# A third one-hot buffer for the held tables, with the id rows moved to a four-slot ring

A Trainium2 kernel in raw Bass, reviewed for correctness before it was run.

## The reference

~~~python
import numpy as np
import jax
import jax.numpy as jnp
def _softmax(x, axis=-1):
    return jax.nn.softmax(x, axis=axis)
def _gelu(x):
    return jax.nn.gelu(x, approximate=True)
def _silu(x):
    return jax.nn.silu(x)
def _sigmoid(x):
    return jax.nn.sigmoid(x)
def _layernorm(x, axis=-1, eps=1e-05):
    m = jnp.mean(x, axis=axis, keepdims=True)
    v = jnp.var(x, axis=axis, keepdims=True)
    return (x - m) / jnp.sqrt(v + eps)
def _scatter_add(tgt, idx, src, axis=0):
    return tgt.at[idx].add(src)
def _segment_sum(src, seg, n):
    return jax.ops.segment_sum(src, seg, n)
kernel_name = 'mk_dlrm_tower_d1_rec_r8_1a6e3d'
def setup_inputs(seed: int=0):
    np.random.seed(seed)
    _w = jnp.asarray
    def _rec_inputs():
        import jax
        import jax.numpy as jnp
        _tk = jax.random.key(seed)
        ids = jnp.stack([jax.random.randint(jax.random.fold_in(_tk, 200 + f), (2048,), 0, v, jnp.int32) for f, v in enumerate([1250, 1250, 1000, 1000, 1000, 1000, 1250, 125000, 12500, 1000, 1250, 12500, 1000, 1250, 12500, 1250, 12500, 1000, 12500, 12500, 12500, 1000, 1250, 1250, 1000, 1000])], axis=1)
        tbl_0 = 0.05 * jax.random.normal(jax.random.fold_in(_tk, 500 + 0), (1250, 128), jnp.float32)
        tbl_1 = 0.05 * jax.random.normal(jax.random.fold_in(_tk, 500 + 1), (1250, 128), jnp.float32)
        tbl_2 = 0.05 * jax.random.normal(jax.random.fold_in(_tk, 500 + 2), (1000, 128), jnp.float32)
        tbl_3 = 0.05 * jax.random.normal(jax.random.fold_in(_tk, 500 + 3), (1000, 128), jnp.float32)
        tbl_4 = 0.05 * jax.random.normal(jax.random.fold_in(_tk, 500 + 4), (1000, 128), jnp.float32)
        tbl_5 = 0.05 * jax.random.normal(jax.random.fold_in(_tk, 500 + 5), (1000, 128), jnp.float32)
        tbl_6 = 0.05 * jax.random.normal(jax.random.fold_in(_tk, 500 + 6), (1250, 128), jnp.float32)
        tbl_7 = 0.05 * jax.random.normal(jax.random.fold_in(_tk, 500 + 7), (125000, 128), jnp.float32)
        tbl_8 = 0.05 * jax.random.normal(jax.random.fold_in(_tk, 500 + 8), (12500, 128), jnp.float32)
        tbl_9 = 0.05 * jax.random.normal(jax.random.fold_in(_tk, 500 + 9), (1000, 128), jnp.float32)
        tbl_10 = 0.05 * jax.random.normal(jax.random.fold_in(_tk, 500 + 10), (1250, 128), jnp.float32)
        tbl_11 = 0.05 * jax.random.normal(jax.random.fold_in(_tk, 500 + 11), (12500, 128), jnp.float32)
        tbl_12 = 0.05 * jax.random.normal(jax.random.fold_in(_tk, 500 + 12), (1000, 128), jnp.float32)
        tbl_13 = 0.05 * jax.random.normal(jax.random.fold_in(_tk, 500 + 13), (1250, 128), jnp.float32)
        tbl_14 = 0.05 * jax.random.normal(jax.random.fold_in(_tk, 500 + 14), (12500, 128), jnp.float32)
        tbl_15 = 0.05 * jax.random.normal(jax.random.fold_in(_tk, 500 + 15), (1250, 128), jnp.float32)
        tbl_16 = 0.05 * jax.random.normal(jax.random.fold_in(_tk, 500 + 16), (12500, 128), jnp.float32)
        tbl_17 = 0.05 * jax.random.normal(jax.random.fold_in(_tk, 500 + 17), (1000, 128), jnp.float32)
        tbl_18 = 0.05 * jax.random.normal(jax.random.fold_in(_tk, 500 + 18), (12500, 128), jnp.float32)
        tbl_19 = 0.05 * jax.random.normal(jax.random.fold_in(_tk, 500 + 19), (12500, 128), jnp.float32)
        tbl_20 = 0.05 * jax.random.normal(jax.random.fold_in(_tk, 500 + 20), (12500, 128), jnp.float32)
        tbl_21 = 0.05 * jax.random.normal(jax.random.fold_in(_tk, 500 + 21), (1000, 128), jnp.float32)
        tbl_22 = 0.05 * jax.random.normal(jax.random.fold_in(_tk, 500 + 22), (1250, 128), jnp.float32)
        tbl_23 = 0.05 * jax.random.normal(jax.random.fold_in(_tk, 500 + 23), (1250, 128), jnp.float32)
        tbl_24 = 0.05 * jax.random.normal(jax.random.fold_in(_tk, 500 + 24), (1000, 128), jnp.float32)
        tbl_25 = 0.05 * jax.random.normal(jax.random.fold_in(_tk, 500 + 25), (1000, 128), jnp.float32)
        _rk = jax.random.fold_in(_tk, 7)
        r_dense_x = -0.000514642 + 1.00011 * jax.random.normal(jax.random.fold_in(_rk, 101), (2048, 128), jnp.float32)
        W_top1 = 0.0456912 * jax.random.normal(jax.random.fold_in(_tk, 801), (479, 512), jnp.float32)
        W_top2 = 0.0441942 * jax.random.normal(jax.random.fold_in(_tk, 802), (512, 256), jnp.float32)
        W_top3 = 0.0625 * jax.random.normal(jax.random.fold_in(_tk, 803), (256, 1), jnp.float32)
        b_top1 = jnp.zeros((512,), jnp.float32)
        b_top2 = jnp.zeros((256,), jnp.float32)
        return (r_dense_x, ids, tbl_0, tbl_1, tbl_2, tbl_3, tbl_4, tbl_5, tbl_6, tbl_7, tbl_8, tbl_9, tbl_10, tbl_11, tbl_12, tbl_13, tbl_14, tbl_15, tbl_16, tbl_17, tbl_18, tbl_19, tbl_20, tbl_21, tbl_22, tbl_23, tbl_24, tbl_25, W_top1, b_top1, W_top2, b_top2, W_top3)
    r_dense_x, ids, tbl_0, tbl_1, tbl_2, tbl_3, tbl_4, tbl_5, tbl_6, tbl_7, tbl_8, tbl_9, tbl_10, tbl_11, tbl_12, tbl_13, tbl_14, tbl_15, tbl_16, tbl_17, tbl_18, tbl_19, tbl_20, tbl_21, tbl_22, tbl_23, tbl_24, tbl_25, W_top1, b_top1, W_top2, b_top2, W_top3 = _rec_inputs()
    def _L0_rec_setup():
        import jax, jax.numpy as jnp
        import numpy as np
        F = 26
        D = 128
        B = 2048
        _TRIU_I, _TRIU_J = np.triu_indices(F + 1, k=1)
        _TRIU_I = jnp.asarray(_TRIU_I)
        _TRIU_J = jnp.asarray(_TRIU_J)
        key = jax.random.key(seed)
        k1, k2 = jax.random.split(key)
        sparse_x = jax.random.normal(k1, (B, F, D), dtype=jnp.float32)
        dense_x = jax.random.normal(k2, (B, D), dtype=jnp.float32)
        return {'sparse_x': sparse_x, 'dense_x': dense_x}
    _L0_rec_all = _L0_rec_setup()
    _L0_rec_in = {k: v for k, v in _L0_rec_all.items() if k in ()}
    del _L0_rec_all
    return {'r_dense_x': r_dense_x, 'ids': ids, 'tbl_0': tbl_0, 'tbl_1': tbl_1, 'tbl_2': tbl_2, 'tbl_3': tbl_3, 'tbl_4': tbl_4, 'tbl_5': tbl_5, 'tbl_6': tbl_6, 'tbl_7': tbl_7, 'tbl_8': tbl_8, 'tbl_9': tbl_9, 'tbl_10': tbl_10, 'tbl_11': tbl_11, 'tbl_12': tbl_12, 'tbl_13': tbl_13, 'tbl_14': tbl_14, 'tbl_15': tbl_15, 'tbl_16': tbl_16, 'tbl_17': tbl_17, 'tbl_18': tbl_18, 'tbl_19': tbl_19, 'tbl_20': tbl_20, 'tbl_21': tbl_21, 'tbl_22': tbl_22, 'tbl_23': tbl_23, 'tbl_24': tbl_24, 'tbl_25': tbl_25, 'W_top1': W_top1, 'b_top1': b_top1, 'W_top2': W_top2, 'b_top2': b_top2, 'W_top3': W_top3}
def reference(r_dense_x, ids, tbl_0, tbl_1, tbl_2, tbl_3, tbl_4, tbl_5, tbl_6, tbl_7, tbl_8, tbl_9, tbl_10, tbl_11, tbl_12, tbl_13, tbl_14, tbl_15, tbl_16, tbl_17, tbl_18, tbl_19, tbl_20, tbl_21, tbl_22, tbl_23, tbl_24, tbl_25, W_top1, b_top1, W_top2, b_top2, W_top3):
    import jax
    import jax.numpy as jnp
    def _L0_rec_ref(sparse_x, dense_x):
        import jax, jax.numpy as jnp
        import numpy as np
        F = 26
        D = 128
        B = 2048
        _TRIU_I, _TRIU_J = np.triu_indices(F + 1, k=1)
        _TRIU_I = jnp.asarray(_TRIU_I)
        _TRIU_J = jnp.asarray(_TRIU_J)
        combined = jnp.concatenate([sparse_x, dense_x[:, None, :]], axis=1)
        interact = jnp.einsum('bfd,bgd->bfg', combined, combined)
        return interact[:, _TRIU_I, _TRIU_J]
    e = jnp.stack([tbl_0[ids[:, 0]], tbl_1[ids[:, 1]], tbl_2[ids[:, 2]], tbl_3[ids[:, 3]], tbl_4[ids[:, 4]], tbl_5[ids[:, 5]], tbl_6[ids[:, 6]], tbl_7[ids[:, 7]], tbl_8[ids[:, 8]], tbl_9[ids[:, 9]], tbl_10[ids[:, 10]], tbl_11[ids[:, 11]], tbl_12[ids[:, 12]], tbl_13[ids[:, 13]], tbl_14[ids[:, 14]], tbl_15[ids[:, 15]], tbl_16[ids[:, 16]], tbl_17[ids[:, 17]], tbl_18[ids[:, 18]], tbl_19[ids[:, 19]], tbl_20[ids[:, 20]], tbl_21[ids[:, 21]], tbl_22[ids[:, 22]], tbl_23[ids[:, 23]], tbl_24[ids[:, 24]], tbl_25[ids[:, 25]]], axis=1)
    z = _L0_rec_ref(e, r_dense_x)
    z = z.reshape(z.shape[0], -1)
    h = jnp.concatenate([z, r_dense_x], axis=1)
    h = jnp.maximum(h @ W_top1 + b_top1, 0.0)
    h = jnp.maximum(h @ W_top2 + b_top2, 0.0)
    y = h @ W_top3
    return y
_drawn_inputs = setup_inputs
def setup_inputs(seed=0):
    import zlib
    import numpy as np
    out = dict(_drawn_inputs(seed))
    spreads = {'b_top1': (0.0, 0.1), 'b_top2': (0.0, 0.1)}
    factors = {}
    for name, (base, spread) in spreads.items():
        noise = np.random.default_rng([zlib.crc32(name.encode()), seed]).standard_normal(out[name].shape)
        drawn = base * np.exp(spread * noise) if base else spread * noise
        out[name] = jnp.asarray(drawn.astype(out[name].dtype))
    for name, factor in factors.items():
        out[name] = (out[name] * factor).astype(out[name].dtype)
    return out
~~~

## The kernel before

This version passed the check below.

~~~python
import concourse.bass as bass
from concourse import mybir
from contextlib import ExitStack
import math
def diagonals(features):
    wide = features - 1
    half = wide // 2
    short = (half - 1) // 3
    split = 2 * short + 1
    first = [1, short + 1, split + 1]
    rest = [(half + 1, 0, half), (split, 0, half), (split, half, half)]
    return [[(n * wide, first[c] + n, 0, wide) for n in range(short)] + [(short * wide, *rest[c])] for c in range(3)]
def pairs(features):
    out = []
    for chunk in diagonals(features):
        for _, d, first, rows in chunk:
            for i in range(first, first + rows):
                a, b = i, i + d
                if b >= features:
                    a, b = i + 1, b - features
                out.append((min(a, b), max(a, b)))
    return out
def dlrm_tower_kernel(nc, x_t, ids_g, ids_h, gathered, held, w1, b1, w2, b2, w3, out):
    fp32 = mybir.dt.float32
    f32r = mybir.dt.float32r
    i32 = mybir.dt.int32
    u32 = mybir.dt.uint32
    ALU = mybir.AluOpType
    ACT = mybir.ActivationFunctionType
    UC = x_t.shape[1]
    UNITS, NH = ids_h.shape[0], ids_h.shape[1] // UC
    D = gathered[0].shape[1]
    B = UNITS * UC
    NG = len(gathered)
    F = NG + 1 + NH
    DENSE = NG
    TILE = 128
    UNIT = UC // TILE
    S = 4
    SIDES = 4
    PAIR = S // SIDES
    M = PAIR * F
    SIDE = 128 // SIDES
    FR = F + 1
    ROWS_UP = SIDE * (SIDES - 1) + M + 1
    BANK = 512
    GB = 16
    BATCHES = UC // S // GB
    HALF = BATCHES // UNIT
    GROUPS = UC // S
    PAIRS = F * (F - 1) // 2
    ZC = 3
    ZR = PAIRS // ZC
    CHUNKS = diagonals(F)
    H1, H2 = w1.shape[1], w2.shape[1]
    N1, N2 = H1 // 128, H2 // 128
    HR = held.shape[0]
    HC = held.shape[1] // (NH * D)
    PIECES = 2
    PC = HC // PIECES
    SLOTS = NH
    PER_ROW = 2
    AHEAD = 2
    BANKS = [(f, min(4, NG - f)) for f in range(0, NG, 4)]
    NB = len(BANKS)
    NP = -(-NH // 2)
    RING = 3
    GRING = 2
    assert UNIT == 2 and N1 == 4 and N2 == 2 and NH % 2 == 0
    assert ZC * ZR == PAIRS and HR == 128 and PC * PIECES == HC and NH % PER_ROW == 0 and GB * M <= BANK
    def merged(*spans):
        at = [(start + (end - start) * (n + 0.5) / len(steps), m, n, step)
              for m, (steps, start, end) in enumerate(spans) for n, step in enumerate(steps)]
        return [step for *_, step in sorted(at)]
    HELD_BACK = [("l1", n) for n in range(1, N1)] + [("l2", n) for n in range(N2)]
    def steps(later, last=False):
        rows = [("rows", w) for w in range(UNIT * NB)]
        tables = [("held", o) for o in range(NH)]
        gram = [("gram", b) for b in range(BATCHES)]
        z = [("z", c) for c in range(ZC)] if later else []
        l1 = [("l1", n) for n in range(1 if last else N1)] if later else []
        l2 = [("l2", n) for n in range(N2)] + [("weigh", 0)] if later and not last else []
        l3 = [("l3", 0)] if later and not last else []
        following = [("next hot", (o, q)) for o in range(2) for q in range(PIECES)]
        found = []
        for step in merged((rows[:NB], 0.05, 0.8), (tables, 0, 1), ([("dense", 0)], 0.6, 0.8), (z, 0.58, 0.64),
                           (l1, 0.9 if last else 0.62, 1)):
            found.append(step)
            if step[0] == "held" and step[1] + 2 < NH:
                found += [("hot", (step[1] + 2, q)) for q in range(PIECES)]
        found += merged((rows[NB:], 0, 1), (gram[:HALF], 0.1, 1), (l2, 0, 0.7), (following[:PIECES], 0, 1))
        return found + [("parts", 0)] + merged((gram[HALF:], 0, 1), (l3, 0, 0.1), (following[PIECES:], 0, 1))
    def is_last(j):
        return j == UNITS - 1
    order = steps(False)
    ring = [(kind, k if kind == "rows" else k // 2) for kind, k in order
            if kind == "rows" or (kind == "held" and k % 2 == 0)]
    NE = len(ring)
    place = {bank: e for e, bank in enumerate(ring)}
    copies = [("dense", 0) if kind == "dense" else (kind, k) if kind == "rows" else (kind, k // 2) for kind, k in order
              if kind in ("rows", "dense") or (kind == "held" and k % 2 == 1)]
    def by_vector(kind, k):
        return False
    act_nth = {c: n for n, c in enumerate(c for c in copies if not by_vector(*c))}
    dve_nth = {c: n for n, c in enumerate(c for c in copies if by_vector(*c))}
    NA, NV = len(act_nth), len(dve_nth)
    def products_by_vector(b):
        return False
    GV = sum(products_by_vector(b) for b in range(BATCHES))
    GA = BATCHES - GV
    ctx = ExitStack()
    with ctx:
        placed_at = {}
        def sb(name, shape, dt):
            placed_at[name] = -(-nc.sbuf_base // 32) * 32
            return ctx.enter_context(nc.sbuf_tensor(name, shape, dt))
        def sem(name):
            return ctx.enter_context(nc.semaphore(name))
        gram = sb("gram", [ROWS_UP, PAIR, F, GROUPS], fp32)
        z_h = sb("z_h", [ZR, ZC, UC], f32r)
        z_l = sb("z_l", [ZR, ZC, UC], f32r)
        h1_h = sb("h1_h", [128, N1, UC], f32r)
        h1_x = sb("h1_x", [128, 2, UC], fp32)
        h2 = nc.alloc_sbuf_tensor_at("h2", [128, N2, UC], fp32, offset=placed_at["z_h"])
        y = nc.alloc_sbuf_tensor_at("y", [1, UC], fp32, offset=placed_at["h1_x"])
        def raw_and_low(name, shape, raw_shape=None, raw_name=None):
            low = sb(name, shape, f32r)
            return nc.alloc_sbuf_tensor_at(raw_name or name[:-1] + "raw", raw_shape or shape, fp32,
                                           offset=placed_at[name]), low
        idx = sb("idx", [128, B // TILE, NG], i32)
        emb = sb("emb", [128, UNIT, NG, D], fp32)
        z_raw, h1_l = raw_and_low("h1_l", [128, N1, UC], [ZR, ZC, UC], "z_raw")
        dense = sb("dense", [128, UC], fp32)
        ident = sb("ident", [128, 128], fp32)
        row_ids = sb("row_ids", [HR, HC], i32)
        ids_row = sb("ids_row", [128, SLOTS, UC], i32)
        hot = sb("hot", [HR, 2, HC, UC], f32r)
        late = {}
        late_at = placed_at["hot"]
        for name, shape, dt in (("z_raw", [ZR, ZC, UC], fp32), ("z_h", [ZR, ZC, UC], f32r), ("z_l", [ZR, ZC, UC], f32r),
                                ("den_h", [128, S, GROUPS], f32r), ("den_l", [128, S, GROUPS], f32r),
                                ("weigh", [128, 2, UC], fp32), ("y", [1, UC], fp32)):
            late[name] = nc.alloc_sbuf_tensor_at("late_" + name, shape, dt, offset=late_at)
            late_at += 4 * math.prod(shape[1:])
        assert late_at <= placed_at["hot"] + 4 * 2 * HC * UC
        held_h = sb("held_h", [HR, NH, HC, D], f32r)
        held_raw, held_l = raw_and_low("held_l", [HR, NH, HC, D])
        feat = sb("feat", [128, UC, F], fp32)
        feat_v = feat[:, :, :].rearrange("d b f -> d f b")
        den_h = sb("den_h", [128, S, GROUPS], f32r)
        den_l = sb("den_l", [128, S, GROUPS], f32r)
        w1z_h = sb("w1z_h", [ZR, ZC, H1], f32r)
        w1z_raw, w1z_l = raw_and_low("w1z_l", [ZR, ZC, H1])
        w1d_h = sb("w1d_h", [128, H1], f32r)
        w1d_raw, w1d_l = raw_and_low("w1d_l", [128, H1])
        w2_h = sb("w2_h", [128, N1, H2], f32r)
        w2_raw, w2_l = raw_and_low("w2_l", [128, N1, H2])
        w3_sb = sb("w3_sb", [128, N2], fp32)
        ones = sb("ones", [128, 1], fp32)
        b1_sb = sb("b1_sb", [128, N1], fp32)
        b2_sb = sb("b2_sb", [128, N2], fp32)
        weight_parts = [tuple(w[:, c, :] for w in (w1z_raw, w1z_h, w1z_l)) for c in range(ZC)]
        weight_parts += [tuple(w[:] for w in (w1d_raw, w1d_h, w1d_l))]
        weight_parts += [tuple(w[:, c:c + 2, :] for w in (w2_raw, w2_h, w2_l)) for c in range(0, N1, 2)]
        NW = len(weight_parts)
        products_dram = nc.dram_tensor("products_dram", [2, S, FR, F, GROUPS], fp32)
        def ps(name, shape):
            return ctx.enter_context(nc.psum_tensor(name, shape, fp32))
        ps_feat = ps("ps_feat", [128, RING, BANK])
        ps_gram = ps("ps_gram", [128, GRING, BANK])
        ps_mix = ps("ps_mix", [128, 2, BANK])
        ps_rows = ps("ps_rows", [128, 1, BANK])
        row_nums = ps_rows[0:HR, 0, 0:HC].bitcast(i32)
        first_ids_in = sem("first_ids_in")
        other_ids_in = sem("other_ids_in")
        rows_in = [[sem(f"rows_in{h}_{w}") for w in range(NB)] for h in range(UNIT)]
        ids_row_in = [sem(f"ids_row_in{p}") for p in range(NH // PER_ROW)]
        dense_in = sem("dense_in")
        held_in = [sem(f"held_in{o}") for o in range(NH)]
        weights_in = sem("weights_in")
        small_in = sem("small_in")
        cleared = sem("cleared")
        numbered = sem("numbered")
        rows_numbered = sem("rows_numbered")
        held_high = sem("held_high")
        held_split = sem("held_split")
        w_high = sem("w_high")
        w_split = sem("w_split")
        hot_made = sem("hot_made")
        hot_used = sem("hot_used")
        rows_full = sem("rows_full")
        held_full = sem("held_full")
        act_out = sem("act_out")
        dve_out = sem("dve_out")
        gram_done = sem("gram_done")
        gram_act = sem("gram_act")
        gram_dve = sem("gram_dve")
        gram_stored = sem("gram_stored")
        dense_high = sem("dense_high")
        dense_low = sem("dense_low")
        z_in = [sem(f"z_in{c}") for c in range(ZC)]
        z_high = sem("z_high")
        z_low = sem("z_low")
        l1_done = sem("l1_done")
        h1_full = sem("h1_full")
        h1_high = sem("h1_high")
        h1_low = sem("h1_low")
        l2_done = sem("l2_done")
        h2_made = sem("h2_made")
        first_weighed = sem("first_weighed")
        weighed = sem("weighed")
        l3_done = sem("l3_done")
        y_made = sem("y_made")
        y_out = sem("y_out")
        block = ctx.enter_context(nc.Block())
        def reached(eng, s, value):
            if value > 0:
                eng.wait_ge(s, value)
        def copied_out(eng, i, *bank):
            if bank in dve_nth:
                reached(eng, dve_out, i * NV + dve_nth[bank] + 1)
            else:
                reached(eng, act_out, i * NA + act_nth[bank] + 1)
        last_bank = {("l1", 0): (ps_feat, 0), ("l1", 1): (ps_feat, 1), ("l1", 2): (ps_feat, 2), ("l1", 3): (ps_gram, 0),
                     ("l2", 0): (ps_gram, 1), ("l2", 1): (ps_mix, 1), ("l3", 0): (ps_rows, 0)}
        mix = {("l1", 0): 0, ("l1", 1): 1, ("l1", 2): 0, ("l1", 3): 1, ("l2", 0): 0, ("l2", 1): 1, ("l3", 0): 0}
        def bank_of(j, kind, k):
            bank, slot = last_bank[kind, k] if is_last(j) else (ps_mix, mix[kind, k])
            return bank[:, slot, 0:UC]
        def products_out(eng, nth):
            if nth < 0:
                return
            i, b = nth // BATCHES, nth % BATCHES
            if products_by_vector(b):
                reached(eng, gram_dve, i * GV + sum(products_by_vector(c) for c in range(b + 1)))
            else:
                reached(eng, gram_act, i * GA + sum(not products_by_vector(c) for c in range(b + 1)))
        def products_copy(i, b):
            src = ps_gram[0:ROWS_UP, (i * BATCHES + b) % GRING, 0:GB * M].rearrange("p (g c) -> p c g", g=GB)
            return gram[:, :, :, b * GB:(b + 1) * GB].rearrange("p s j g -> p (s j) g"), src
        def slot_of(i, bank):
            return (i * NE + place[bank]) % RING
        def feature_bank(i, kind, k):
            if kind == "rows":
                h, (first, n) = k // NB, BANKS[k % NB]
                src = ps_feat[:, slot_of(i, (kind, k)), 0:n * TILE].rearrange("d (f b) -> d f b", f=n)
                return src, slice(first, first + n), slice(h * TILE, (h + 1) * TILE)
            if kind == "held":
                src = ps_feat[:, slot_of(i, (kind, k)), 0:2 * UC].rearrange("d (f b) -> d f b", f=2)
                return src, slice(DENSE + 1 + 2 * k, DENSE + 3 + 2 * k), slice(0, UC)
            return dense[:].unsqueeze(1), slice(DENSE, DENSE + 1), slice(0, UC)
        def z_of(j):
            return (late["z_raw"], late["z_h"], late["z_l"]) if is_last(j) else (z_raw, z_h, z_l)
        def dense_of(j):
            return (late["den_h"], late["den_l"]) if is_last(j) else (den_h, den_l)
        def weigh_of(j):
            return late["weigh"] if j == UNITS - 2 else h1_x
        def y_of(j):
            return late["y"] if j == UNITS - 2 else y
        def dense_cols():
            return dense[:].rearrange("d (g s) -> d s g", s=S)
        def load_table(eng, o):
            eng.dma_start(held_raw[:, o, :, :], held[:, o * HC * D:(o + 1) * HC * D].rearrange("p (c d) -> p c d", c=HC)
                          ).then_inc(held_in[o], 16)
        def store_products(eng, i, which):
            for s in which:
                side, within = divmod(s, PAIR)
                row = side * SIDE + within * F
                eng.dma_start(products_dram[i % 2, s, :, :, :], gram[row:row + FR, within, :, :]).then_inc(gram_stored, 16)
        def load_pairs(eng, i, which):
            for c, chunk in enumerate(CHUNKS):
                for p, d, row, rows in chunk[which]:
                    at = (i % 2) * S * FR * F * GROUPS + (row * (F + 1) + d) * GROUPS
                    eng.dma_start(z_of(i)[0][p:p + rows, c, :],
                                  bass.AP(products_dram, at, [[(F + 1) * GROUPS, rows], [FR * F * GROUPS, S], [1, GROUPS]])
                                  ).then_inc(z_in[c], 16)
        @block.sync
        def _(sp):
            def weights():
                for c in range(ZC):
                    sp.dma_start(w1z_raw[:, c, :], w1[c * ZR:(c + 1) * ZR, :]).then_inc(weights_in, 16)
                sp.dma_start(w1d_raw[:], w1[PAIRS:PAIRS + D, :]).then_inc(weights_in, 16)
                sp.dma_start(w2_raw[:], w2.rearrange("(c p) n -> p c n", p=128)).then_inc(weights_in, 16)
                sp.dma_start(w3_sb[:], w3[:, :]).then_inc(small_in, 16)
                sp.dma_start(b1_sb[:], b1[:, :]).then_inc(small_in, 16)
                sp.dma_start(b2_sb[:], b2[:, :]).then_inc(small_in, 16)
            def load_dense(i):
                reached(sp, dense_low, i)
                sp.dma_start(dense[:], x_t[i * D:(i + 1) * D, :]).then_inc(dense_in, 16)
            def load_ids_rows(i, p):
                reached(sp, hot_made, ((i - 1) * NH + (p + 1) * PER_ROW) * PIECES)
                sp.dma_start(ids_row[:, p * PER_ROW:(p + 1) * PER_ROW, :].rearrange("q o b -> q (o b)"),
                             ids_h[i:i + 1, p * PER_ROW * UC:(p + 1) * PER_ROW * UC].to_broadcast([128, PER_ROW * UC])
                             ).then_inc(ids_row_in[p], 16)
            def products_through_dram(i):
                sp.wait_ge(gram_act, (i + 1) * GA)
                reached(sp, gram_dve, (i + 1) * GV)
                store_products(sp, i, range(S // 2) if is_last(i) else range(S))
                sp.wait_ge(gram_stored, (i + 1) * S * 16)
                if is_last(i):
                    sp.wait_ge(hot_used, UNITS * NH)
                else:
                    reached(sp, l2_done, i * N2)
                load_pairs(sp, i, slice(0, 3) if is_last(i) else slice(None))
            def store_y(j):
                sp.wait_ge(y_made, j + 1)
                sp.dma_start(out[:, j * UC:(j + 1) * UC], y_of(j)[:]).then_inc(y_out, 16)
            sp.dma_start(idx[:, 0:UNIT, :], ids_g[:, 0:UNIT, :]).then_inc(first_ids_in, 16)
            load_ids_rows(0, 0)
            sp.wait_ge(held_in[0], 16)
            for o in range(AHEAD, NH):
                if o % PER_ROW == 0:
                    load_ids_rows(0, o // PER_ROW)
                load_table(sp, o)
                if o == AHEAD:
                    sp.dma_start(idx[:, UNIT:, :], ids_g[:, UNIT:, :]).then_inc(other_ids_in, 16)
            load_dense(0)
            for i in range(UNITS):
                if i == 0:
                    weights()
                if not is_last(i):
                    for p in range(NH // PER_ROW):
                        load_ids_rows(i + 1, p)
                    load_dense(i + 1)
                if i > 0 and not is_last(i):
                    store_y(i - 1)
                products_through_dram(i)
            store_y(UNITS - 2)
            store_y(UNITS - 1)
            sp.wait_ge(y_out, 16 * UNITS)
        @block.gpsimd
        def _(pool):
            nc.gpsimd.iota(row_ids[:], pattern=[[1, HC]], base=0, channel_multiplier=HC).then_inc(numbered, 1)
            pool.wait_ge(cleared, 1)
            nc.gpsimd.affine_select(out=ident[:], in_=ident[:], compare_op=ALU.not_equal, fill=1.0, base=0,
                                    pattern=[[-1, 128]], channel_multiplier=1).then_inc(numbered, 1)
            def gather(i):
                for h in range(UNIT):
                    for w, (first, count) in enumerate(BANKS):
                        reached(pool, rows_full, (i - 1) * UNIT * NB + h * NB + w + 1)
                        for f in range(first, first + count):
                            table = gathered[f]
                            pool.indirect_dma_start(
                                emb[:, h, f, :], None, table,
                                bass.IndirectOffsetOnAxis(
                                    ap=idx[:, i * UNIT + h, f:f + 1].bitcast(u32), axis=0),
                            ).then_inc(rows_in[h][w], 16)
            pool.wait_ge(first_ids_in, 16)
            gather(0)
            pool.wait_ge(other_ids_in, 16)
            for i in range(1, UNITS):
                gather(i)
        @block.tensor
        def _(pe):
            def bank_free(i, bank):
                nth = i * NE + place[bank] - RING
                if nth >= 0:
                    copied_out(pe, nth // NE, *ring[nth % NE])
            def rows(i, k):
                h, w = k // NB, k % NB
                first, count = BANKS[w]
                bank_free(i, ("rows", k))
                pe.wait_ge(rows_in[h][w], 16 * count * (i + 1))
                for f in range(count):
                    ins = nc.tensor.transpose(ps_feat[:, slot_of(i, ("rows", k)), f * TILE:(f + 1) * TILE],
                                              emb[:, h, first + f, :], ident[:])
                ins.then_inc(rows_full, 1)
            def table(i, o):
                n = i * NH + o
                if o % 2 == 0:
                    bank_free(i, ("held", o // 2))
                if i == 0:
                    pe.wait_ge(held_split, o + 1)
                dst = ps_feat[:, slot_of(i, ("held", o // 2)), (o % 2) * UC:(o % 2 + 1) * UC]
                for c in range(HC):
                    if c % PC == 0:
                        pe.wait_ge(hot_made, n * PIECES + c // PC + 1)
                    nc.tensor.matmul(dst, held_h[:, o, c, :], hot[:, n % 2, c, :], start=c == 0, stop=False)
                    ins = nc.tensor.matmul(dst, held_l[:, o, c, :], hot[:, n % 2, c, :], start=False, stop=c == HC - 1)
                ins.then_inc(hot_used, 1)
            def products(i, b):
                if b % HALF == 0:
                    h = b // HALF
                    tile = [c for c in copies if c[0] != "rows" or c[1] // NB <= h]
                    for out_of, count, nths in ((act_out, NA, act_nth), (dve_out, NV, dve_nth)):
                        mine = [nths[c] for c in tile if c in nths]
                        if mine:
                            pe.wait_ge(out_of, i * count + max(mine) + 1)
                nth = i * BATCHES + b
                products_out(pe, nth - GRING)
                for g in range(GB):
                    for side in range(SIDES):
                        b0 = (b * GB + g) * S + side * PAIR
                        two = feat[:, b0:b0 + PAIR, :].rearrange("d s f -> d (s f)")
                        ins = nc.tensor.matmul(ps_gram[side * SIDE:side * SIDE + M, nth % GRING, g * M:(g + 1) * M],
                                               two, two, start=True, stop=True)
                ins.then_inc(gram_done, 1)
            def three(w_high, w_low, v_high, v_low):
                return [(w_high, v_high), (w_high, v_low), (w_low, v_high)]
            def l2_terms(k, c):
                n = slice(k * 128, (k + 1) * 128)
                return three(w2_h[:, c, n], w2_l[:, c, n], h1_h[:, c, :], h1_l[:, c, :])
            def l1_chunk(j, k, c):
                n = slice(k * 128, (k + 1) * 128)
                if c == 0:
                    terms = three(w1d_h[:, n], w1d_l[:, n], *(part[:, :, :] for part in dense_of(j)))
                else:
                    terms = three(w1z_h[:, c - 1, n], w1z_l[:, c - 1, n], *(part[:, c - 1, :] for part in z_of(j)[1:]))
                for m, term in enumerate(terms):
                    ins = nc.tensor.matmul(bank_of(j, "l1", k), *term, start=c == 0 and m == 0,
                                           stop=c == ZC and m == 2)
                if c == ZC:
                    ins.then_inc(l1_done, 1)
            def mix_free(j, kind, k):
                if kind == "l1" and k == 0:
                    reached(pe, y_made, j)
                elif kind == "l1" and k == 1:
                    reached(pe, h2_made, j * N2)
                elif kind == "l1":
                    pe.wait_ge(h1_high, j * N1 + k - 1)
                elif kind == "l2":
                    pe.wait_ge(h1_high, j * N1 + 3 + k)
                else:
                    pe.wait_ge(h2_made, j * N2 + 1)
            def later(j, kind, k):
                if not is_last(j):
                    mix_free(j, kind, k)
                if kind == "l1":
                    if k == 0:
                        pe.wait_ge(dense_low, j + 1)
                        pe.wait_ge(w_split, NW)
                    for c in range(ZC + 1):
                        if k == 0 and c > 0:
                            pe.wait_ge(z_low, j * ZC + c)
                        l1_chunk(j, k, c)
                elif kind == "l2":
                    for c in range(N1 - 1):
                        if k == 0:
                            pe.wait_ge(h1_low, j * N1 + c + 1)
                        for m, term in enumerate(l2_terms(k, c)):
                            nc.tensor.matmul(bank_of(j, "l2", k), *term, start=c == 0 and m == 0, stop=False)
                    if k == N2 - 1:
                        pe.wait_ge(h1_low, (j + 1) * N1)
                        for other in range(N2):
                            for m, term in enumerate(l2_terms(other, N1 - 1)):
                                ins = nc.tensor.matmul(bank_of(j, "l2", other), *term, start=False, stop=m == 2)
                            ins.then_inc(l2_done, 1)
                elif kind == "l3" and is_last(j):
                    o = bank_of(j, kind, k)
                    for c in range(N2):
                        pe.wait_ge(h2_made, j * N2 + c + 1)
                        ins = nc.tensor.matmul(o[0:1, :], w3_sb[:, c:c + 1], h2[:, c, :], start=c == 0, stop=c == N2 - 1)
                    ins.then_inc(l3_done, 1)
                elif kind == "l3":
                    pe.wait_ge(weighed, j + 1)
                    nc.tensor.matmul(bank_of(j, kind, k)[0:1, :], ones[:], weigh_of(j)[:, 1, :], start=True, stop=True
                                     ).then_inc(l3_done, 1)
            def unit(i):
                for kind, k in steps(i > 0, is_last(i)):
                    if kind == "rows":
                        rows(i, k)
                    elif kind == "held":
                        table(i, k)
                    elif kind == "gram":
                        products(i, k)
                    elif kind in ("l1", "l2", "l3"):
                        later(i - 1, kind, k)
            pe.wait_ge(numbered, 2)
            pe.wait_ge(cleared, 3)
            unit(0)
            pe.wait_ge(small_in, 48)
            for i in range(1, UNITS):
                unit(i)
            j = UNITS - 1
            for kind, k in HELD_BACK:
                later(j - 1, kind, k)
            products_out(pe, (j + 1) * BATCHES - 1)
            products_out(pe, (j + 1) * BATCHES - 2)
            pe.wait_ge(dense_low, j + 1)
            for n in range(N1):
                l1_chunk(j, n, 0)
            for n in range(N1):
                for c in range(ZC):
                    if n == 0:
                        pe.wait_ge(z_low, j * ZC + c + 1)
                    l1_chunk(j, n, c + 1)
            later(j - 1, "l3", 0)
            pe.wait_ge(h2_made, j * N2)
            for n in range(N2):
                later(j, "l2", n)
            later(j, "l3", 0)
        @block.scalar
        def _(act):
            def table_high(o):
                act.wait_ge(held_in[o], 16)
                nc.scalar.copy(held_h[:, o, :, :], held_raw[:, o, :, :]).then_inc(held_high, 1)
            def weights_high(n):
                if n == 0:
                    act.wait_ge(weights_in, 16 * (ZC + 2))
                raw, high, _ = weight_parts[n]
                nc.scalar.copy(high, raw).then_inc(w_high, 1)
            def features(i, kind, k):
                if (kind, k) not in act_nth:
                    return
                if kind == "dense":
                    act.wait_ge(dense_in, 16 * (i + 1))
                    reached(act, gram_done, i * BATCHES)
                elif kind == "rows":
                    act.wait_ge(rows_full, i * UNIT * NB + k + 1)
                else:
                    act.wait_ge(hot_used, i * NH + 2 * k + 2)
                src, f, b = feature_bank(i, kind, k)
                nc.scalar.copy(feat_v[:, f, b], src).then_inc(act_out, 1)
            def dense_part(i):
                if is_last(i):
                    act.wait_ge(hot_used, UNITS * NH)
                else:
                    reached(act, l1_done, i * N1)
                nc.scalar.copy(dense_of(i)[0][:], dense_cols()).then_inc(dense_high, 1)
            def products(i, b):
                if products_by_vector(b):
                    return
                if b < 2:
                    reached(act, gram_stored, i * S * 16)
                act.wait_ge(gram_done, i * BATCHES + b + 1)
                nc.scalar.copy(*products_copy(i, b)).then_inc(gram_act, 1)
            def later(j, kind, k):
                if kind == "z":
                    act.wait_ge(z_in[k], 16 * len(CHUNKS[k]) * (j + 1))
                    if not is_last(j):
                        reached(act, l1_done, j * N1)
                        reached(act, weighed, j)
                    raw, high, _ = z_of(j)
                    nc.scalar.copy(high[:, k, :], raw[:, k, :]).then_inc(z_high, 1)
                elif kind == "l1":
                    act.wait_ge(h1_full, j * N1 + k + 1)
                    nc.scalar.activation(h1_h[:, k, :], bank_of(j, kind, k), ACT.Relu, bias=b1_sb[:, k:k + 1]
                                         ).then_inc(h1_high, 1)
                elif kind == "l2" and k == N2 - 1:
                    for n in range(N2):
                        act.wait_ge(l2_done, j * N2 + n + 1)
                        nc.scalar.activation(h2[:, n, :], bank_of(j, "l2", n), ACT.Relu,
                                             bias=b2_sb[:, n:n + 1]).then_inc(h2_made, 1)
            def unit(i):
                for kind, k in steps(i > 0, is_last(i)):
                    if kind in ("rows", "dense"):
                        features(i, kind, k)
                    elif kind == "held" and k % 2 == 1:
                        features(i, kind, k // 2)
                    elif kind == "gram":
                        products(i, k)
                        if i == 0 and k == 0:
                            for n in range(NW):
                                weights_high(n)
                    elif kind == "parts":
                        dense_part(i)
                    elif kind in ("z", "l1", "l2"):
                        later(i - 1, kind, k)
                    elif kind == "hot" and k[1] == 0 and i == 0 and k[0] + 1 < NH:
                        table_high(k[0] + 1)
            for o in range(AHEAD):
                load_table(act, o)
            act.wait_ge(cleared, 2)
            nc.scalar.copy(h1_x[:, 1, 0:1], ones[:])
            for o in range(3):
                table_high(o)
            unit(0)
            act.wait_ge(small_in, 48)
            for i in range(1, UNITS):
                unit(i)
            act.wait_ge(gram_act, UNITS * GA)
            reached(act, gram_dve, UNITS * GV)
            store_products(act, UNITS - 1, range(S // 2, S))
            for kind, k in HELD_BACK:
                if kind == "l1":
                    later(UNITS - 2, kind, k)
            act.wait_ge(gram_stored, UNITS * S * 16)
            load_pairs(act, UNITS - 1, slice(3, None))
            later(UNITS - 2, "l2", N2 - 1)
            for c in range(ZC):
                later(UNITS - 1, "z", c)
            for n in range(N1):
                later(UNITS - 1, "l1", n)
            later(UNITS - 1, "l2", N2 - 1)
        @block.vector
        def _(dve):
            nc.vector.memset(ident[:], 0.0).then_inc(cleared, 1)
            nc.vector.memset(ones[:], 1.0).then_inc(cleared, 1)
            nc.vector.memset(ps_gram[:], 0.0).then_inc(cleared, 1)
            def table_low(o):
                dve.wait_ge(held_high, o + 1)
                nc.vector.tensor_tensor(held_l[:, o, :, :], held_raw[:, o, :, :], held_h[:, o, :, :].bitcast(fp32),
                                        ALU.subtract).then_inc(held_split, 1)
            def weights_low(n):
                dve.wait_ge(w_high, n + 1)
                raw, high, low = weight_parts[n]
                nc.vector.tensor_tensor(low, raw, high.bitcast(fp32), ALU.subtract).then_inc(w_split, 1)
            def one_hot(i, o, q):
                n = i * NH + o
                if q == 0:
                    dve.wait_ge(ids_row_in[o // PER_ROW], 16 * (i + 1))
                    reached(dve, hot_used, n - 1)
                chunks = slice(q * PC, (q + 1) * PC)
                nc.vector.tensor_tensor(hot[:, n % 2, chunks, :],
                                        bass.AP(ids_row, (n % SLOTS) * UC, [[SLOTS * UC, HR], [0, PC], [1, UC]]),
                                        row_nums[:, chunks].unsqueeze(2).to_broadcast([HR, PC, UC]),
                                        ALU.is_equal).then_inc(hot_made, 1)
            def features(i, kind, k):
                if (kind, k) not in dve_nth:
                    return
                dve.wait_ge(rows_full, i * UNIT * NB + k + 1)
                src, f, b = feature_bank(i, kind, k)
                nc.vector.tensor_copy(feat_v[:, f, b], src).then_inc(dve_out, 1)
            def dense_part(i):
                dve.wait_ge(dense_high, i + 1)
                high, low = dense_of(i)
                nc.vector.tensor_tensor(low[:], dense_cols(), high[:].bitcast(fp32), ALU.subtract
                                        ).then_inc(dense_low, 1)
            def products(i, b):
                if not products_by_vector(b):
                    return
                if b < 2:
                    reached(dve, gram_stored, i * S * 16)
                dve.wait_ge(gram_done, i * BATCHES + b + 1)
                nc.vector.tensor_copy(*products_copy(i, b)).then_inc(gram_dve, 1)
            def weigh(j):
                dve.wait_ge(h2_made, (j + 1) * N2)
                to = weigh_of(j)
                nc.vector.tensor_scalar(to[:, 0, :], h2[:, 0, :], w3_sb[:, 0:1], None, ALU.mult
                                        ).then_inc(first_weighed, 1)
                dve.wait_ge(first_weighed, j + 1)
                nc.vector.scalar_tensor_tensor(to[:, 1, :], h2[:, 1, :], w3_sb[:, 1:2], to[:, 0, :],
                                               ALU.mult, ALU.add).then_inc(weighed, 1)
            def h1_lower(j, k):
                dve.wait_ge(h1_high, j * N1 + k + 1)
                dve.wait_ge(h1_full, j * N1 + k + 1)
                nc.vector.tensor_tensor(h1_l[:, k, :], h1_x[:, k % 2, :], h1_h[:, k, :].bitcast(fp32),
                                        ALU.subtract).then_inc(h1_low, 1)
            def later(j, kind, k):
                if kind == "z":
                    dve.wait_ge(z_high, j * ZC + k + 1)
                    raw, high, low = z_of(j)
                    nc.vector.tensor_tensor(low[:, k, :], raw[:, k, :], high[:, k, :].bitcast(fp32),
                                            ALU.subtract).then_inc(z_low, 1)
                elif kind == "l1":
                    dve.wait_ge(l1_done, j * N1 + k + 1)
                    if k == 0:
                        reached(dve, y_out, 16 * min(j, UNITS - 2))
                    if k >= 2:
                        dve.wait_ge(h1_low, j * N1 + k - 1)
                    nc.vector.tensor_scalar(h1_x[:, k % 2, :], bank_of(j, kind, k), b1_sb[:, k:k + 1], 0.0, ALU.add, ALU.max
                                            ).then_inc(h1_full, 1)
                    if k >= 1:
                        h1_lower(j, k - 1)
                    if k == N1 - 1:
                        h1_lower(j, k)
                elif kind == "weigh":
                    dve.wait_ge(h1_low, (j + 1) * N1)
                    weigh(j)
                elif kind == "l3":
                    dve.wait_ge(l3_done, j + 1)
                    nc.vector.tensor_copy(y_of(j)[:].rearrange("o (g s) -> o s g", s=S),
                                          bank_of(j, kind, k)[0:1, :].rearrange("o (s g) -> o s g", s=S)).then_inc(y_made, 1)
            def unit(i):
                for kind, k in steps(i > 0, is_last(i)):
                    if kind == "hot":
                        if i == 0 and k[1] == 0:
                            table_low(k[0])
                        one_hot(i, *k)
                        if i == 1 and k[1] == PIECES - 1 and k[0] - 2 < NW:
                            weights_low(k[0] - 2)
                    elif kind == "next hot":
                        if not is_last(i):
                            one_hot(i + 1, *k)
                    elif kind in ("rows", "dense"):
                        features(i, kind, k)
                    elif kind == "parts":
                        dense_part(i)
                    elif kind == "gram":
                        products(i, k)
                    elif kind in ("z", "l1", "weigh", "l3"):
                        later(i - 1, kind, k)
            dve.wait_ge(numbered, 1)
            nc.vector.tensor_copy(row_nums, row_ids[:]).then_inc(rows_numbered, 1)
            dve.wait_ge(rows_numbered, 1)
            for o in range(2):
                for q in range(PIECES):
                    one_hot(0, o, q)
                table_low(o)
            unit(0)
            dve.wait_ge(small_in, 48)
            for i in range(1, UNITS):
                unit(i)
            for kind, k in HELD_BACK:
                if kind == "l1":
                    later(UNITS - 2, kind, k)
            for c in range(ZC):
                later(UNITS - 1, "z", c)
            later(UNITS - 2, "weigh", 0)
            for n in range(N1):
                later(UNITS - 1, "l1", n)
            later(UNITS - 2, "l3", 0)
            later(UNITS - 1, "l3", 0)
SAMPLES = 256
HELD = 10
def kernel(**inputs):
    import numpy as _np
    import concourse.bacc as _bacc
    from concourse import mybir as _mybir
    from concourse.bass_utils import run_bass_kernel_spmd as _run
    lay = {name: _np.asarray(a) for name, a in inputs.items()}
    nt = lay["ids"].shape[1]
    fewest = min(lay[f"tbl_{t}"].shape[0] for t in range(nt))
    held = [t for t in range(nt) if lay[f"tbl_{t}"].shape[0] == fewest][:HELD]
    gathered = [t for t in range(nt) if t not in held]
    place = gathered + [nt] + held
    row = {}
    for a in range(nt + 1):
        for b in range(a + 1, nt + 1):
            row[a, b] = len(row)
    order = [row[tuple(sorted((place[a], place[b])))] for a, b in pairs(nt + 1)]
    order += list(range(len(row), lay["W_top1"].shape[0]))
    assert sorted(order) == list(range(lay["W_top1"].shape[0]))
    lay["W_top1"] = lay["W_top1"][order]
    lay["ids_h"] = lay["ids"][:, held].reshape(-1, SAMPLES, HELD).transpose(0, 2, 1).reshape(-1, HELD * SAMPLES)
    short = -fewest % 128
    lay["held"] = _np.concatenate([_np.pad(lay.pop(f"tbl_{t}"), ((0, short), (0, 0))).reshape(128, -1) for t in held], 1)
    lay["ids"] = lay["ids"][:, gathered].reshape(-1, 128, len(gathered)).transpose(1, 0, 2)
    dim = lay["r_dense_x"].shape[1]
    lay["dense_t"] = lay.pop("r_dense_x").reshape(-1, SAMPLES, dim).transpose(0, 2, 1).reshape(-1, SAMPLES)
    for name in ("b_top1", "b_top2", "W_top3"):
        lay[name] = lay[name].reshape(-1, 128).T
    nc = _bacc.Bacc("TRN2", target_bir_lowering=False, num_devices=1)
    arrays, ap = {}, {}
    for name, a in lay.items():
        a = _np.ascontiguousarray(a)
        arrays[f"in_{name}"] = a
        ap[name] = nc.dram_tensor(f"in_{name}", a.shape, _mybir.dt.from_np(a.dtype), kind="ExternalInput").ap()
    rows = lay["ids_h"].shape[0] * SAMPLES
    out = nc.dram_tensor("out_y", (1, rows), _mybir.dt.float32, kind="ExternalOutput").ap()
    dlrm_tower_kernel(nc, ap["dense_t"], ap["ids"], ap["ids_h"], [ap[f"tbl_{t}"] for t in gathered],
                      ap["held"], ap["W_top1"], ap["b_top1"], ap["W_top2"],
                      ap["b_top2"], ap["W_top3"], out)
    r = _run(nc, [arrays], core_ids=[0])
    return r.results[0]["out_y"].reshape(rows, 1)
~~~

## The change

The change gives the one-hot matrices three buffers instead of two, so the vector engine can run three held tables ahead of the tensor engine. To pay for the extra SBUF, the id rows shrink from ten resident rows to a ring of four slots of two rows, with one semaphore per slot. The fifth id pair of the next unit is loaded after the products have been stored. The step schedule, the preamble and the weight splitting are shifted to the new lead, `HOTS`.

~~~diff
--- before.py
+++ after.py
@@ -57,10 +57,11 @@
     HR = held.shape[0]
     HC = held.shape[1] // (NH * D)
     PIECES = 2
     PC = HC // PIECES
-    SLOTS = NH
     PER_ROW = 2
+    ROW_SLOTS = 4
+    HOTS = 3
     AHEAD = 2
     BANKS = [(f, min(4, NG - f)) for f in range(0, NG, 4)]
     NB = len(BANKS)
     NP = -(-NH // 2)
@@ -80,17 +81,17 @@
         z = [("z", c) for c in range(ZC)] if later else []
         l1 = [("l1", n) for n in range(1 if last else N1)] if later else []
         l2 = [("l2", n) for n in range(N2)] + [("weigh", 0)] if later and not last else []
         l3 = [("l3", 0)] if later and not last else []
-        following = [("next hot", (o, q)) for o in range(2) for q in range(PIECES)]
+        following = [("next hot", (o, q)) for o in range(HOTS) for q in range(PIECES)]
         found = []
         for step in merged((rows[:NB], 0.05, 0.8), (tables, 0, 1), ([("dense", 0)], 0.6, 0.8), (z, 0.58, 0.64),
                            (l1, 0.9 if last else 0.62, 1)):
             found.append(step)
-            if step[0] == "held" and step[1] + 2 < NH:
-                found += [("hot", (step[1] + 2, q)) for q in range(PIECES)]
-        found += merged((rows[NB:], 0, 1), (gram[:HALF], 0.1, 1), (l2, 0, 0.7), (following[:PIECES], 0, 1))
-        return found + [("parts", 0)] + merged((gram[HALF:], 0, 1), (l3, 0, 0.1), (following[PIECES:], 0, 1))
+            if step[0] == "held" and step[1] + HOTS < NH:
+                found += [("hot", (step[1] + HOTS, q)) for q in range(PIECES)]
+        found += merged((rows[NB:], 0, 1), (gram[:HALF], 0.1, 1), (l2, 0, 0.7), (following[:HOTS * PIECES // 2], 0, 1))
+        return found + [("parts", 0)] + merged((gram[HALF:], 0, 1), (l3, 0, 0.1), (following[HOTS * PIECES // 2:], 0, 1))
     def is_last(j):
         return j == UNITS - 1
     order = steps(False)
     ring = [(kind, k if kind == "rows" else k // 2) for kind, k in order
@@ -132,18 +133,18 @@
         z_raw, h1_l = raw_and_low("h1_l", [128, N1, UC], [ZR, ZC, UC], "z_raw")
         dense = sb("dense", [128, UC], fp32)
         ident = sb("ident", [128, 128], fp32)
         row_ids = sb("row_ids", [HR, HC], i32)
-        ids_row = sb("ids_row", [128, SLOTS, UC], i32)
-        hot = sb("hot", [HR, 2, HC, UC], f32r)
+        ids_row = sb("ids_row", [128, ROW_SLOTS * PER_ROW, UC], i32)
+        hot = sb("hot", [HR, HOTS, HC, UC], f32r)
         late = {}
         late_at = placed_at["hot"]
         for name, shape, dt in (("z_raw", [ZR, ZC, UC], fp32), ("z_h", [ZR, ZC, UC], f32r), ("z_l", [ZR, ZC, UC], f32r),
                                 ("den_h", [128, S, GROUPS], f32r), ("den_l", [128, S, GROUPS], f32r),
                                 ("weigh", [128, 2, UC], fp32), ("y", [1, UC], fp32)):
             late[name] = nc.alloc_sbuf_tensor_at("late_" + name, shape, dt, offset=late_at)
             late_at += 4 * math.prod(shape[1:])
-        assert late_at <= placed_at["hot"] + 4 * 2 * HC * UC
+        assert late_at <= placed_at["hot"] + 4 * HOTS * HC * UC
         held_h = sb("held_h", [HR, NH, HC, D], f32r)
         held_raw, held_l = raw_and_low("held_l", [HR, NH, HC, D])
         feat = sb("feat", [128, UC, F], fp32)
         feat_v = feat[:, :, :].rearrange("d b f -> d f b")
@@ -173,9 +174,9 @@
         row_nums = ps_rows[0:HR, 0, 0:HC].bitcast(i32)
         first_ids_in = sem("first_ids_in")
         other_ids_in = sem("other_ids_in")
         rows_in = [[sem(f"rows_in{h}_{w}") for w in range(NB)] for h in range(UNIT)]
-        ids_row_in = [sem(f"ids_row_in{p}") for p in range(NH // PER_ROW)]
+        ids_row_in = [sem(f"ids_row_in{p}") for p in range(ROW_SLOTS)]
         dense_in = sem("dense_in")
         held_in = [sem(f"held_in{o}") for o in range(NH)]
         weights_in = sem("weights_in")
         small_in = sem("small_in")
@@ -287,20 +288,24 @@
             def load_dense(i):
                 reached(sp, dense_low, i)
                 sp.dma_start(dense[:], x_t[i * D:(i + 1) * D, :]).then_inc(dense_in, 16)
             def load_ids_rows(i, p):
-                reached(sp, hot_made, ((i - 1) * NH + (p + 1) * PER_ROW) * PIECES)
-                sp.dma_start(ids_row[:, p * PER_ROW:(p + 1) * PER_ROW, :].rearrange("q o b -> q (o b)"),
+                nth = i * (NH // PER_ROW) + p
+                reached(sp, hot_made, (nth - ROW_SLOTS + 1) * PER_ROW * PIECES)
+                slot = nth % ROW_SLOTS * PER_ROW
+                sp.dma_start(ids_row[:, slot:slot + PER_ROW, :].rearrange("q o b -> q (o b)"),
                              ids_h[i:i + 1, p * PER_ROW * UC:(p + 1) * PER_ROW * UC].to_broadcast([128, PER_ROW * UC])
-                             ).then_inc(ids_row_in[p], 16)
+                             ).then_inc(ids_row_in[nth % ROW_SLOTS], 16)
             def products_through_dram(i):
                 sp.wait_ge(gram_act, (i + 1) * GA)
                 reached(sp, gram_dve, (i + 1) * GV)
                 store_products(sp, i, range(S // 2) if is_last(i) else range(S))
                 sp.wait_ge(gram_stored, (i + 1) * S * 16)
                 if is_last(i):
                     sp.wait_ge(hot_used, UNITS * NH)
                 else:
+                    for p in range(ROW_SLOTS, NH // PER_ROW):
+                        load_ids_rows(i + 1, p)
                     reached(sp, l2_done, i * N2)
                 load_pairs(sp, i, slice(0, 3) if is_last(i) else slice(None))
             def store_y(j):
                 sp.wait_ge(y_made, j + 1)
@@ -318,9 +323,9 @@
             for i in range(UNITS):
                 if i == 0:
                     weights()
                 if not is_last(i):
-                    for p in range(NH // PER_ROW):
+                    for p in range(ROW_SLOTS):
                         load_ids_rows(i + 1, p)
                     load_dense(i + 1)
                 if i > 0 and not is_last(i):
                     store_y(i - 1)
@@ -374,10 +379,10 @@
                 dst = ps_feat[:, slot_of(i, ("held", o // 2)), (o % 2) * UC:(o % 2 + 1) * UC]
                 for c in range(HC):
                     if c % PC == 0:
                         pe.wait_ge(hot_made, n * PIECES + c // PC + 1)
-                    nc.tensor.matmul(dst, held_h[:, o, c, :], hot[:, n % 2, c, :], start=c == 0, stop=False)
-                    ins = nc.tensor.matmul(dst, held_l[:, o, c, :], hot[:, n % 2, c, :], start=False, stop=c == HC - 1)
+                    nc.tensor.matmul(dst, held_h[:, o, c, :], hot[:, n % HOTS, c, :], start=c == 0, stop=False)
+                    ins = nc.tensor.matmul(dst, held_l[:, o, c, :], hot[:, n % HOTS, c, :], start=False, stop=c == HC - 1)
                 ins.then_inc(hot_used, 1)
             def products(i, b):
                 if b % HALF == 0:
                     h = b // HALF
@@ -597,13 +602,15 @@
                 nc.vector.tensor_tensor(low, raw, high.bitcast(fp32), ALU.subtract).then_inc(w_split, 1)
             def one_hot(i, o, q):
                 n = i * NH + o
                 if q == 0:
-                    dve.wait_ge(ids_row_in[o // PER_ROW], 16 * (i + 1))
-                    reached(dve, hot_used, n - 1)
+                    nth = n // PER_ROW
+                    dve.wait_ge(ids_row_in[nth % ROW_SLOTS], 16 * (nth // ROW_SLOTS + 1))
+                    reached(dve, hot_used, n - HOTS + 1)
                 chunks = slice(q * PC, (q + 1) * PC)
-                nc.vector.tensor_tensor(hot[:, n % 2, chunks, :],
-                                        bass.AP(ids_row, (n % SLOTS) * UC, [[SLOTS * UC, HR], [0, PC], [1, UC]]),
+                nc.vector.tensor_tensor(hot[:, n % HOTS, chunks, :],
+                                        bass.AP(ids_row, n % (ROW_SLOTS * PER_ROW) * UC,
+                                                [[ROW_SLOTS * PER_ROW * UC, HR], [0, PC], [1, UC]]),
                                         row_nums[:, chunks].unsqueeze(2).to_broadcast([HR, PC, UC]),
                                         ALU.is_equal).then_inc(hot_made, 1)
             def features(i, kind, k):
                 if (kind, k) not in dve_nth:
@@ -666,10 +673,10 @@
                     if kind == "hot":
                         if i == 0 and k[1] == 0:
                             table_low(k[0])
                         one_hot(i, *k)
-                        if i == 1 and k[1] == PIECES - 1 and k[0] - 2 < NW:
-                            weights_low(k[0] - 2)
+                        if i == 1 and k[1] == PIECES - 1 and k[0] - HOTS < NW:
+                            weights_low(k[0] - HOTS)
                     elif kind == "next hot":
                         if not is_last(i):
                             one_hot(i + 1, *k)
                     elif kind in ("rows", "dense"):
@@ -682,9 +689,9 @@
                         later(i - 1, kind, k)
             dve.wait_ge(numbered, 1)
             nc.vector.tensor_copy(row_nums, row_ids[:]).then_inc(rows_numbered, 1)
             dve.wait_ge(rows_numbered, 1)
-            for o in range(2):
+            for o in range(HOTS):
                 for q in range(PIECES):
                     one_hot(0, o, q)
                 table_low(o)
             unit(0)
~~~

## The check

The check is the build for the chip, then a run in the instruction-level simulator with its race detector on. The run must end, and the outputs must be finite and agree with the reference within bounds. The ways it can end:

A. it passes
B. a data race: two accesses to the same memory (SBUF, PSUM or DRAM) that nothing orders, a PSUM bank conflict among them
C. a semaphore race: a wait that different increments can meet, or an increment or clear that is not ordered with a wait and can change what the wait sees
D. deadlock or hang: instructions wait on each other for ever, whether the build finds the cycle, the simulator stops, or the run times out
E. NaN or inf turns up in an output or on the way
F. wrong values: finite, but they differ from the reference by more than the check allows
G. a read of memory that was never written or still holds another tile's data, or an access out of bounds
H. the build refuses the kernel: no space, an operand or instruction that the hardware rules do not allow, or a check of the builder such as low-precision accumulation
I. the chip stops the program with an error

## The review, before the run

Sizes: UNITS=8, NH=10, NG=16, F=27, UC=256, HC=8, PC=4, PIECES=2, HOTS=3, ROW_SLOTS=4, NW=6.

**One-hot ring (safe).** One-hot `n` writes slot `n % 3`, last read by table n-3. `reached(dve, hot_used, n - HOTS + 1)` waits for n-2 finished tables, that is 0..n-3. The tensor engine reads `hot[:, n % HOTS, c, :]` after `hot_made` reaches `n * PIECES + c // PC + 1`. The order is 0..2 in the preamble, 3..9 after held 0..6, then `next hot` 0..2 split 3+3. The count therefore stays in step.

**Id ring (safe).** Pair `nth` overwrites pair nth-4. The wait `(nth - ROW_SLOTS + 1) * PER_ROW * PIECES` equals 4(nth-3) and covers pair nth-4. The slot `nth % 4 * 2` matches the read offset `n % 8 * UC`, and the row pitch is 2048. A slot's semaphore is raised again only after its previous load was waited for and consumed.

**Sync order (no cycle).** At start p=4 waits for 4 one-hots, which need only pair 0. In loop i, p=0..3 wait for 20i+8, +12, +16 and +20. The moved p=4 waits for 20i+24, which unit i's own `next hot` steps supply. Pair 4 is needed only at hot 8 of the next unit.

**Late aliases (safe).** They use 14336 of 24576 bytes, behind `hot_used >= UNITS * NH`.

**Space.** My total is about 211360 bytes per partition against about 212,800 usable. It is tight but fits.

**Weight split (safe).** `k[0] - HOTS` runs 0..6 and the guard keeps 0..5, so all six `weights_low` calls happen.

**Held-table split (least trusted).** The vector preamble does `table_low(0..2)` and the hot steps do `table_low(3..9)`, which is complete.

The scalar engine was not changed. It runs `for o in range(3): table_high(o)`, then on each hot step of unit 0 `table_high(k[0] + 1)`. Hot steps used to start at 2, giving 3..9. They now start at 3, giving 4..9. `table_high(3)` is never issued.

Consequences, in order:
- `table_low(3)` waits `held_high >= 4`. The fourth increment now comes from `table_high(4)`.
- The only wait on `held_in[3]` was inside `table_high(3)`, so nothing now waits on that semaphore. `table_low(3)` reads `held_raw[:, 3]` and writes the aliased `held_l[:, 3]` with no wait on the load's own semaphore. The scalar engine's wait on `held_in[4]` is for another load. The Trainium skill ("DMA: Bandwidth & Descriptors") says that two DMAs on one queue are not ordered, and only the completion semaphore shows that data has landed.
- The same instruction reads `held_h[:, 3]`, which nobody wrote, so the subtraction gives NaN.
- `held_high` ends at 9. `table_low(9)` waits for 10, so the vector engine stops. The tensor engine then stops at `held_split >= 10`.

One missing call thus gives a load without its own wait, an uninitialised read and a later hang. The load without its own wait and the NaN belong to `table_low(3)`; the hang comes six tables later. The raw table is the first operand of that subtract, and the detector follows semaphores, so the unordered DMA is the likeliest first report. If the checks run in another order, E, G or D would be reported instead.

**Numerics.** Otherwise unchanged: the same high/low split and the same accumulation order.

Chances: A 2%, B 42%, C 2%, D 24%, E 15%, F 1%, G 11%, H 2%, I 1%.

Forecast: B

## The result

The version read memory that it had not written, or went out of bounds.

~~~text
RuntimeError: Attempt to read data for sbuf tensor held_h (id: 29) accessed memory that's uninitialized
~~~

## The repair

A later version passed the same check. Against the failing version:

~~~diff
--- before.py
+++ after.py
@@ -561,13 +561,13 @@
                         dense_part(i)
                     elif kind in ("z", "l1", "l2"):
                         later(i - 1, kind, k)
-                    elif kind == "hot" and k[1] == 0 and i == 0 and k[0] + 1 < NH:
-                        table_high(k[0] + 1)
+                    elif kind == "hot" and k[1] == 0 and i == 0:
+                        table_high(k[0])
             for o in range(AHEAD):
                 load_table(act, o)
             act.wait_ge(cleared, 2)
             nc.scalar.copy(h1_x[:, 1, 0:1], ones[:])
-            for o in range(3):
+            for o in range(HOTS):
                 table_high(o)
             unit(0)
             act.wait_ge(small_in, 48)
~~~

## Which parts matter

Each of these was run through the same check:

- only the part of the repair at lines 564 to 565 (from `elif kind == "hot" and k[1] == 0 and i == 0 and k[0] + 1 < NH:`) of the failing version: passed the check
- only the part of the repair at lines 570 to 570 (from `for o in range(3):`) of the failing version: read memory that it had not written, or went out of bounds, as before

## Why

The scalar engine and the vector engine split the held tables between them. `table_high(o)` writes `held_h[:, o, :, :]` and raises `held_high`. `table_low(o)` waits for `held_high` and reads that slice. Each side has a preamble loop and then works on the `hot` steps of unit 0, so the two lists must both cover tables 0 to 9.

In the version that passed, `step[1] + 2` gave hot steps 2 to 9. The scalar engine ran `for o in range(3): table_high(o)` and then `table_high(k[0] + 1)` for steps 2 to 8, which gives 3 to 9. The guard `k[0] + 1 < NH` dropped step 9. That makes ten calls.

With `HOTS = 3` the hot steps are 3 to 9. The scalar code was left as it was. Its preamble still gives 0, 1, 2, and its hot steps now give 4 to 9. Table 3 has fallen between the two, and nine calls remain. The vector side was changed to match: `for o in range(HOTS)` gives `table_low` 0 to 2 and the hot steps give 3 to 9.

The wait does not catch this, because `held_high` is a count and does not say which table was written. `table_low(3)` runs `dve.wait_ge(held_high, o + 1)`, which needs 4. The calls for tables 0, 1, 2 and 4 supply 4. The instruction then reads `held_h[:, 3]`, which no instruction ever writes. This matches the message about `held_h` being "uninitialized".

The message names no instruction. The code does: the tensor engine reads `held_h[:, 3]` only after `held_split` reaches 4, and that fourth increment is `table_low(3)` itself. The vector read therefore comes first.

The same omission leaves a missing wait and a fault that the run did not reach:
- `held_in[3]` was waited for only inside `table_high(3)`, so the load of `held_raw[:, 3]` now has no wait of its own.
- `held_high` ends at 9 while `table_low(9)` needs 10, so the vector engine would wait on an increment that no line makes.

The repair at lines 564 to 565 decides it. It drops the offset and its guard, so the hot steps give `table_high(k[0])` for 3 to 9, ten calls with the preamble. Run alone, this part passed. It is a cure: the missing copy is issued, the wait on `held_in[3]` comes back, and the count reaches 10.

Line 570 changes `range(3)` to `range(HOTS)`. With `HOTS = 3` these are the same loop. Run alone, it failed as before. It only ties the preamble to the constant for later changes.

Another repair would keep `k[0] + 1` and start with `range(HOTS + 1)`, which gives 0 to 3 and then 4 to 9. That is not run.

## On a chip

Yes. By the code, `held_high` stops at 9 and `table_low(9)` waits for 10, so the kernel would never finish; the Trainium skill ("Debugging Trainium Hangs") lists semaphore waits that cannot be met as a cause of hangs. Before that, `table_low(3)` would use whatever `held_h[:, 3]` held; no chip run is shown.

## The review in hindsight

The review named the cause exactly: `table_high(3)` is never issued, because the scalar lists are 0 to 2 and 4 to 9. It also found the read in `table_low(3)` of a slice "which nobody wrote". It then chose B instead of G, at 42% against 11%.

The step that went wrong is "The raw table is the first operand of that subtract, and the detector follows semaphores, so the unordered DMA is the likeliest first report." It assumed that a race would be reported before the unwritten read and that operand order decides. No line of the kernel supports either.

It also weighed "the subtraction gives NaN" as E at 15%, above G. The operand was a slice with no writer anywhere in the kernel. The read of it is itself a fault and comes before any NaN can be produced. The slice is unwritten whatever the timing.

The trace that found the gap is sound: it followed the engine whose code had not changed through the new step numbers.

## What to carry to other kernels

When a lead or buffer depth changes in a schedule that several engines walk, list the indices each engine covers in its preamble and in its steps, including engines whose code the change leaves alone. A literal such as `range(3)` beside an offset such as `k[0] + 1` encodes the old depth. A counting semaphore does not show which item was produced, so a skipped item lets the consumer go ahead on the next one's increment. Compare the set of items as well as the count.
